# A change to a kernel

A Trainium2 kernel in Tile for eight cores. Each change is traced through the code before it is run; then its result is given, and at the end why.

## The inputs

From the reference program:

~~~python
kernel_name = 'mk_adaln_ffn_d1_seqx_r4_e3c43f'
~~~

The reference program's inputs, by name, type and shape, before any split over the cores:

~~~text
x: bfloat16 [16, 256, 512]
cond_2048: bfloat16 [16, 512]
L0_cond_W_emb: bfloat16 [512, 1024]
L0_cond_b_emb: bfloat16 [1024]
L0_cond_g_norm: bfloat16 [512]
L0_cond_W_qkv: bfloat16 [512, 1536]
L0_cond_g_q: bfloat16 [32]
L0_cond_g_k: bfloat16 [32]
L0_cond_W_out: bfloat16 [512, 512]
L0_ffn_w_fc: bfloat16 [2048, 512]
L0_ffn_w_proj: bfloat16 [512, 2048]
~~~

## The kernel

This version passes the check below.

~~~python
import ml_dtypes
import numpy as np
from concourse import mybir
import concourse.bass as bass
from concourse.libnrt import ArmIdentity
from concourse.kernels.custom_comms.operand import get_peer_info
BF = mybir.dt.bfloat16
F32 = mybir.dt.float32
ALU = mybir.AluOpType
ACT = mybir.ActivationFunctionType
AX = mybir.AxisListType
ALL8 = ("core_a", "core_b", "hbm")
GROUPS = [list(range(8))]
EPS = 1e-6
LOGIT_SAFE = 64.0
CLIP = (128.0 - 1e-6) / 128.0
def input_shard_spec():
    return {
        "x": (ALL8, None, None),
        "cond_2048": (ALL8, None),
        "L0_ffn_w_fc": (ALL8, None),
        "L0_ffn_w_proj": (None, ALL8),
    }
def kernel(tc, ins, outs):
    nc = tc.nc
    x_d, cond_d = ins["x"], ins["cond_2048"]
    wemb_d, bemb_d, gn_d = ins["L0_cond_W_emb"], ins["L0_cond_b_emb"], ins["L0_cond_g_norm"]
    wqkv_d, gq_d, gk_d, wout_d = ins["L0_cond_W_qkv"], ins["L0_cond_g_q"], ins["L0_cond_g_k"], ins["L0_cond_W_out"]
    wfc_d, wproj_d = ins["L0_ffn_w_fc"], ins["L0_ffn_w_proj"]
    out_d = outs[0]
    const_np = np.zeros((128, 288), np.float32)
    const_np[:, 0:128] = np.eye(128)
    for p in range(128):
        const_np[p, 128 + p // 32] = 1.0 / 32
        for u in range(4):
            const_np[32 * u + p // 32, 160 + p] = 1.0
    const_d = nc.inline_tensor(const_np.astype(ml_dtypes.bfloat16), name="consts")
    def follow(later, earlier):
        tc.add_manual_dep(later.ins, earlier.ins.name, mybir.DependencyInfo(mybir.DependencyClass.NoSync, mybir.DependencyReason.DATA), reason="issue order")
    with tc.sbuf_pool(name="sb", bufs=1) as sb, tc.sbuf_pool(name="wk", bufs=2) as wk, tc.sbuf_pool(name="w1", bufs=1) as w1, tc.psum_pool(name="ps", bufs=2) as ps:
        with tc.manual_schedule(engines={mybir.EngineType.PE}):
            nc.scalar.preload_act_table_set("natural_log_exp_and_others")
            small = sb.tile([20, 128], BF, name="small")
            gsm = sb.tile([2, 128], BF, name="gsm")
            consts = sb.tile([128, 288], BF, name="consts_sb")
            xt = sb.tile([128, 4, 512], BF, name="xt")
            wemb = sb.tile([128, 4, 1024], BF, name="wemb", tag="early")
            wqkv = sb.tile([128, 4, 1536], BF, name="wqkv")
            wfp = sb.tile([128, 2, 1024], BF, name="wfp")
            wout = sb.tile([128, 4, 512], BF, name="wout")
            wemb_v = wemb_d[:, :].rearrange("(c p) n -> p c n", p=128)
            wqkv_v = wqkv_d[:, :].rearrange("(c p) n -> p c n", p=128)
            x_v = x_d[:, :, :].rearrange("b (t p) d -> p b t d", p=128)
            nc.sync.dma_start(out=xt[:, 0:2, :], in_=x_v[:, 0])
            nc.sync.dma_start(out=xt[:, 2:4, :], in_=x_v[:, 1])
            nc.sync.dma_start(out=wemb[:, 0:3, :], in_=wemb_v[:, 0:3, :])
            nc.sync.dma_start(out=consts[:, 0:128], in_=const_d[:, 0:128])
            nc.sync.dma_start(out=small[0:8, :], in_=cond_d[:, :].rearrange("b (c p) -> (b c) p", p=128))
            nc.sync.dma_start(out=small[8:16, :], in_=bemb_d[:].rearrange("(c p) -> c p", p=128))
            nc.sync.dma_start(out=small[16:20, :], in_=gn_d[:].rearrange("(c p) -> c p", p=128))
            nc.sync.dma_start(out=wemb[:, 3:4, :], in_=wemb_v[:, 3:4, :])
            nc.sync.dma_start(out=wqkv[:, :, 0:256], in_=wqkv_v[:, :, 0:256])
            nc.sync.dma_start(out=wqkv[:, :, 512:768], in_=wqkv_v[:, :, 512:768])
            nc.sync.dma_start(out=gsm[0:1, :].rearrange("o (r d) -> o r d", r=4), in_=gq_d[:].unsqueeze(0).unsqueeze(0).broadcast_to((1, 4, 32)))
            nc.sync.dma_start(out=gsm[1:2, :].rearrange("o (r d) -> o r d", r=4), in_=gk_d[:].unsqueeze(0).unsqueeze(0).broadcast_to((1, 4, 32)))
            nc.sync.dma_start(out=consts[:, 128:288], in_=const_d[:, 128:288])
            nc.sync.dma_start(out=wfp[:, 0, :].rearrange("p (a b) -> p a b", a=2), in_=wfc_d[:, :].rearrange("(a p) d -> p a d", p=128))
            nc.sync.dma_start(out=wfp[:, 1, :].rearrange("p (a b) -> p a b", a=4), in_=wproj_d[:, :].rearrange("(a p) d -> p a d", p=128))
            for col, n in ((1024, 512), (256, 256), (768, 256)):
                nc.sync.dma_start(out=wqkv[:, :, col:col + n], in_=wqkv_v[:, :, col:col + n])
            nc.sync.dma_start(out=wout[:], in_=wout_d[:, :].rearrange("(c p) n -> p c n", p=128))
            ident = consts[:, 0:128]
            blk = consts[:, 128:160]
            sel = consts[:, 160:288]
            ones = sb.tile([128, 512], BF, name="ones")
            nc.vector.memset(ones[:], 1.0)
            onesf = sb.tile([128, 128], F32, name="onesf")
            nc.vector.memset(onesf[:], 1.0)
            epst = sb.tile([128, 1], F32, name="epst")
            nc.vector.memset(epst[:], EPS)
            halfn = sb.tile([128, 4], F32, name="halfn")
            nc.gpsimd.memset(halfn[:], -0.5)
            p_warm = ps.tile([128, 1024], F32, name="p_warm", tag="big")
            def warm(n, src):
                for _ in range(n):
                    nc.tensor.matmul(p_warm[:, 0:256], ones[:, 0:128], src[:, 0:256], start=True, stop=True)
            ssq = sb.tile([128, 4], F32, name="ssq")
            rx = sb.tile([128, 4], F32, name="rx")
            xs = sb.tile([128, 4, 512], BF, name="xs")
            for b in range(2):
                for t in (2 * b, 2 * b + 1):
                    junk = w1.tile([128, 512], BF, name="junk", tag="junk")
                    nc.scalar.activation(junk[:], xt[:, t, :], ACT.Square, accum_out=ssq[:, t:t + 1])
                bs = slice(2 * b, 2 * b + 2)
                nc.scalar.activation(rx[:, bs], ssq[:, bs], ACT.Ln, bias=epst[:], scale=1.0 / 512)
                nc.scalar.activation(rx[:, bs], rx[:, bs], ACT.Exp, scale=-0.5)
                for t in (2 * b, 2 * b + 1):
                    nc.vector.tensor_scalar(xs[:, t, :], xt[:, t, :], rx[:, t:t + 1], None, ALU.mult)
                if b == 0:
                    warm(24, ones)
                    p_small = ps.tile([128, 20], BF, name="p_small", tag="sm")
                    nc.tensor.transpose(p_small[:], small[0:20, :], ident[0:20, 0:20])
                    condT = sb.tile([128, 8], BF, name="condT")
                    nc.vector.tensor_copy(condT[:], p_small[:, 0:8])
                    smT = sb.tile([128, 20], F32, name="smT")
                    nc.vector.tensor_copy(smT[:], p_small[:])
            xm = sb.tile([128, 4, 512], BF, name="xm")
            p_xa = ps.tile([128, 2, 512], BF, name="p_xa", tag="mid")
            p_xb = ps.tile([128, 512], BF, name="p_xb", tag="sm")
            p_xc = ps.tile([128, 512], BF, name="p_xc", tag="big")
            p_xv = [p_xa[:, 0, :], p_xa[:, 1, :], p_xb[:], p_xc[:]]
            def x_trans(b):
                for t in (2 * b, 2 * b + 1):
                    for c in range(4):
                        nc.tensor.transpose(p_xv[c][:, t * 128:(t + 1) * 128], xs[:, t, c * 128:(c + 1) * 128], ident)
            cond_v = condT[:].rearrange("p (b c) -> p c b", b=2)
            p_s1 = ps.tile([128, 8, 2], F32, name="p_s1", tag="sm")
            p_s2 = ps.tile([128, 8, 2], F32, name="p_s2", tag="mid")
            ss0 = sb.tile([128, 8, 2], F32, name="ss0")
            ss = sb.tile([128, 8, 2], F32, name="ss")
            x_trans(0)
            for j in range(8):
                for c in range(3):
                    nc.tensor.matmul(p_s1[:, j, :], wemb[:, c, j * 128:(j + 1) * 128], cond_v[:, c, :], start=(c == 0), stop=(c == 2))
            x_trans(1)
            nc.vector.tensor_tensor(ss0[:], p_s1[:], smT[:, 8:16].unsqueeze(2).broadcast_to((128, 8, 2)), ALU.add)
            for j in range(8):
                nc.tensor.matmul(p_s2[:, j, :], wemb[:, 3, j * 128:(j + 1) * 128], cond_v[:, 3, :], start=True, stop=True)
            nc.vector.tensor_tensor(ss[:], p_s2[:], ss0[:], ALU.add)
            aa = sb.tile([128, 4, 2], F32, name="aa")
            nc.vector.scalar_tensor_tensor(aa[:], ss[:, 0:4, :], 1.0, smT[:, 16:20].unsqueeze(2).broadcast_to((128, 4, 2)), ALU.add, ALU.mult)
            warm(12, xs[:, 3, :])
            for c, b in ((0, 0), (0, 1), (3, 0), (3, 1), (1, 0), (1, 1), (2, 0), (2, 1)):
                bt = slice(b * 256, (b + 1) * 256)
                if c < 3:
                    nc.vector.tensor_scalar(xm[:, c, bt], p_xv[c][:, bt], aa[:, c, b:b + 1], ss[:, 4 + c, b:b + 1], ALU.mult, ALU.add)
                else:
                    nc.scalar.activation(xm[:, c, bt], p_xv[c][:, bt], ACT.Identity, scale=aa[:, c, b:b + 1], bias=ss[:, 4 + c, b:b + 1])
            asum = sb.tile([128, 2], F32, name="asum")
            allsum = sb.tile([1, 8, 2], F32, name="allsum")
            gam = sb.tile([128, 2], F32, name="gam")
            thr = sb.tile([128, 2], F32, name="thr")
            nthr = sb.tile([128, 2], F32, name="nthr")
            wT = sb.tile([128, 2, 1024], BF, name="wT")
            wall = [sb.tile([128, 8, 1024], BF, name=f"wall{i}") for i in range(2)]
            def w_abs():
                junkw = w1.tile([128, 1024], BF, name="junkw", tag="junk")
                nc.vector.tensor_reduce(asum[:, 0:1], wfp[:, 0, :], AX.X, ALU.add, apply_absolute_value=True)
                nc.scalar.activation(junkw[:], wfp[:, 1, :], ACT.Abs, accum_out=asum[:, 1:2])
            def w_sum():
                p_as = ps.tile([128, 2], F32, name="p_as", tag="sm")
                nc.tensor.matmul(p_as[:], onesf[:], asum[:], start=True, stop=True)
                mysum = sb.tile([1, 2], F32, name="mysum")
                nc.vector.tensor_copy(mysum[:], p_as[0:1, :])
                with tc.collective(replica_groups=GROUPS, shared_outs=[allsum[:]], sems=1) as cc:
                    (recv,) = cc.sems
                    inc = cc.remote_dma_broadcast_einops(allsum[:], mysum[:], remote_sem=recv, repeat="R p f -> S p R f")
                    cc.wait_inc(recv, inc, acquire=[allsum[:]])
            def w_thr():
                p_gm = ps.tile([128, 8, 2], F32, name="p_gm", tag="sm")
                nc.tensor.matmul(p_gm[:].rearrange("p a b -> p (a b)"), onesf[0:1, :], allsum[:].rearrange("p a b -> p (a b)"), start=True, stop=True)
                gsum = sb.tile([128, 2], F32, name="gsum")
                nc.vector.tensor_reduce(gsum[:], p_gm[:].rearrange("p a b -> p b a"), AX.X, ALU.add)
                nc.vector.tensor_scalar(gam[:], gsum[:], 1.0 / (2048 * 512), None, ALU.mult)
                nc.vector.tensor_scalar(thr[:], gam[:], EPS, 0.5, ALU.add, ALU.mult)
                nc.vector.tensor_scalar(nthr[:], thr[:], -1.0, None, ALU.mult)
            def w_ternary(i):
                eng = nc.gpsimd
                neg = wk.tile([128, 1024], BF, name="neg", tag="hc")
                eng.tensor_scalar(neg[:], wfp[:, i, :], nthr[:, i:i + 1], None, ALU.is_lt)
                pos = wk.tile([128, 1024], BF, name="pos", tag="hh")
                eng.tensor_scalar(pos[:], wfp[:, i, :], thr[:, i:i + 1], None, ALU.is_gt)
                return pos, neg
            def w_sub(pn):
                wtn = wk.tile([128, 1024], BF, name="wtn", tag="hT")
                nc.gpsimd.tensor_tensor(wtn[:], pn[0][:], pn[1][:], ALU.subtract)
                return wtn
            def w_trans(i, wtn):
                p_w = ps.tile([128, 1024], BF, name="p_w", tag="mid")
                if i == 0:
                    for c in range(4):
                        for a in range(2):
                            nc.tensor.transpose(p_w[:, c * 256 + a * 128:c * 256 + (a + 1) * 128], wtn[:, a * 512 + c * 128:a * 512 + (c + 1) * 128], ident)
                    nc.vector.tensor_copy(wT[:, i, :], p_w[:])
                else:
                    for c in range(2):
                        for a in range(4):
                            nc.tensor.transpose(p_w[:, c * 512 + a * 128:c * 512 + (a + 1) * 128], wtn[:, a * 256 + c * 128:a * 256 + (c + 1) * 128], ident)
                    nc.vector.tensor_copy(wT[:, i, :], p_w[:])
            def w_send(i):
                with tc.collective(replica_groups=GROUPS, shared_outs=[wall[i][:]], sems=1) as cc:
                    (recv,) = cc.sems
                    inc = cc.remote_dma_broadcast_einops(wall[i][:], wT[:, i, :], remote_sem=recv, repeat="R p f -> S p R f")
                    cc.wait_inc(recv, inc, acquire=[wall[i][:]])
            qT = sb.tile([128, 4, 512], BF, name="qT")
            kT = sb.tile([128, 4, 512], BF, name="kT")
            vt = sb.tile([128, 4, 512], BF, name="vt")
            oT = sb.tile([128, 4, 512], BF, name="oT")
            pvs = {}
            def v_mm(t, tag, cs=(0, 1, 2, 3)):
                if 0 in cs:
                    pvs[t] = ps.tile([128, 512], F32, name="p_v", tag=tag)
                for c in cs:
                    nc.tensor.matmul(pvs[t][:], xm[:, c, t * 128:(t + 1) * 128], wqkv[:, c, 1024:1536], start=(c == 0), stop=(c == 3))
            def v_copy(t, act=False):
                if act:
                    nc.scalar.copy(vt[:, t, :], pvs[t][:])
                else:
                    nc.vector.tensor_copy(vt[:, t, :], pvs[t][:])
            raws, rss = {}, {}
            pqs = {}
            def qk_a(g, parts=(0, 1)):
                if 0 in parts:
                    raws[g] = sb.tile([128, 2, 512], BF, name=f"raw{g}"), wk.tile([128, 2, 512], BF, name="sq")
                    pqs[g] = ps.tile([128, 2, 512], F32, name="p_q", tag="big")
                for i in parts:
                    col = i * 512 + g * 128
                    for c in (0, 1, 3, 2):
                        nc.tensor.matmul(pqs[g][:, i, :], wqkv[:, c, col:col + 128], xm[:, c, :], start=(c == 0), stop=(c == 2))
            def qk_r(g):
                rw, sq = raws[g]
                nc.scalar.copy(rw[:], pqs[g][:])
                nc.vector.tensor_tensor(sq[:], rw[:], rw[:], ALU.mult)
            def qk_copy(g, i):
                nc.vector.tensor_copy(raws[g][0][:, i, :], pqs[g][:, i, :])
            def qk_square(g):
                rw, sq = raws[g]
                nc.vector.tensor_tensor(sq[:], rw[:], rw[:], ALU.mult)
            def qk_m(gs):
                n = 64 * len(gs)
                p_ms = ps.tile([128, 512], F32, name="p_ms", tag="sm")
                for u in range(2 * len(gs)):
                    nc.tensor.matmul(p_ms[32 * u:32 * u + 32, :], blk, raws[gs[u // 2]][1][:, u % 2, :], start=True, stop=True, tile_position=(0, 32 * u))
                lnm = wk.tile([128, 512], F32, name="lnm", tag="h")
                nc.scalar.activation(lnm[0:n, :], p_ms[0:n, :], ACT.Ln, bias=epst[0:n, :])
                rs = wk.tile([128, 512], BF, name="rs")
                nc.scalar.activation(rs[0:n, :], lnm[0:n, :], ACT.Exp, scale=-0.5)
                for k, g in enumerate(gs):
                    rss[g] = rs, 2 * k
            def qk_b(g):
                rs, u0 = rss[g]
                pbs = [ps.tile([128, 512], F32, name="p_b", tag="mid") for i in range(2)]
                for i in range(2):
                    r = slice(32 * (u0 + i), 32 * (u0 + i) + 32)
                    nc.tensor.matmul(pbs[i][:], sel[r, :], rs[r, :], start=True, stop=True, tile_position=(32 * (u0 + i), 0))
                nc.vector.tensor_tensor(qT[:, g, :], raws[g][0][:, 0, :], pbs[0][:], ALU.mult)
                nc.vector.scalar_tensor_tensor(kT[:, g, :], raws[g][0][:, 1, :], gqk[:], pbs[1][:], ALU.mult, ALU.mult)
            gqk = sb.tile([128, 1], F32, name="gqk")
            def gains():
                p_g = ps.tile([128, 2], BF, name="p_g", tag="sm")
                nc.tensor.transpose(p_g[:], gsm[:], ident[0:2, 0:2])
                gT = sb.tile([128, 2], F32, name="gT")
                nc.vector.tensor_copy(gT[:], p_g[:])
                nc.vector.tensor_tensor(gqk[:], gT[:, 0:1], gT[:, 1:2], ALU.mult)
                gqkb = sb.tile([128, 1], BF, name="gqkb")
                nc.vector.tensor_copy(gqkb[:], gqk[:])
                return gqkb
            def logit_flag(gqkb):
                p_gr = ps.tile([1, 128], F32, name="p_gr", tag="sm")
                nc.tensor.matmul(p_gr[:], gqkb[:], ident, start=True, stop=True)
                gmax = sb.tile([1, 1], F32, name="gmax")
                nc.vector.tensor_reduce(gmax[:], p_gr[:], AX.X, ALU.max, apply_absolute_value=True)
                flag = sb.tile([1, 1], mybir.dt.int32, name="flag")
                nc.vector.tensor_scalar(flag[:], gmax[:], LOGIT_SAFE / 32.0 ** 0.5, None, ALU.is_gt)
                return flag
            def spin(n):
                p_sp = ps.tile([128, 1024], F32, name="p_sp", tag="big")
                for _ in range(n):
                    nc.tensor.matmul(p_sp[:, 0:512], ident, ones[:], start=True, stop=True)
            live = {}
            def L(b, g, hps=(0, 1)):
                for hp in hps:
                    p_l = ps.tile([128, 2, 2, 256], F32, name="p_l", tag="big")
                    for kt in range(2):
                        k0 = b * 256 + kt * 128
                        for j2 in range(2):
                            j = hp * 2 + j2
                            r = slice(32 * j, 32 * j + 32)
                            nc.tensor.matmul(p_l[:, j2, kt, :], kT[r, g, k0:k0 + 128], qT[r, g, b * 256:(b + 1) * 256], start=True, stop=True, tile_position=(32 * j, 0))
                    pt = wk.tile([128, 2, 2, 256], BF, name=f"pt{hp}", bufs=3)
                    exp_ops.append(nc.scalar.activation(pt[:], p_l[:], ACT.Exp, scale=32.0 ** -0.5))
                    live.setdefault((b, g), []).append(pt)
            exp_ops = []
            def P(b, g, fill=0):
                pts = live.pop((b, g))
                p_o = ps.tile([128, 2, 256], F32, name="p_o", tag="sm")
                for _ in range(fill):
                    nc.tensor.matmul(p_o[:].rearrange("p a b -> p (a b)"), ident, ones[:], start=True, stop=True)
                for z in range(2):
                    for kt in range(2):
                        for j in range(4):
                            r = slice(32 * j, 32 * j + 32)
                            h = 4 * g + j
                            w = vt[:, 2 * b + kt, h * 32:(h + 1) * 32] if z == 0 else ones[:, 0:32]
                            nc.tensor.matmul(p_o[r, z, :], w, pts[j // 2][:, j % 2, kt, :], start=(kt == 0), stop=(kt == 1), tile_position=(0, 32 * j))
                pos[b, g] = p_o
            pos, lnd = {}, {}
            def P_ln(b, g):
                lnd[b, g] = lns = wk.tile([128, 256], F32, name="lns")
                nc.scalar.activation(lns[:], pos[b, g][:, 1, :], ACT.Ln)
            def P_rec(b, g):
                rec = wk.tile([128, 256], F32, name="rec")
                exp_ops.append(nc.scalar.activation(rec[:], lnd[b, g][:], ACT.Exp, scale=-1.0))
                nc.vector.tensor_tensor(oT[:, g, b * 256:(b + 1) * 256], rec[:], pos[b, g][:, 0, :], ALU.mult)
            qTf, kTf, oTf, vtf = (a[:].rearrange("p c n -> p (c n)") for a in (qT, kT, oT, vt))
            def attend_with_max(last):
                with tc.For_i(0, 2) as b, tc.For_i(0, 4) as g:
                    base = g * 512 + b * 256
                    qkh = w1.tile([32, 4, 2, 256], BF, name="qkh", tag="junk")
                    for j in range(4):
                        r = slice(32 * j, 32 * j + 32)
                        nc.scalar.copy(qkh[:, j, 0, :], qTf[r, bass.ds(base, 256)])
                        nc.vector.tensor_copy(qkh[:, j, 1, :], kTf[r, bass.ds(base, 256)])
                    vh = w1.tile([128, 2, 128], BF, name="vh", tag="junkm")
                    for kt in range(2):
                        nc.vector.tensor_copy(vh[:, kt, :], vtf[:, bass.ds(b * 1024 + g * 128 + kt * 512, 128)])
                    for qt in range(2):
                        p_ls = [ps.tile([128, 2, 256], F32, name="p_lm", tag="mid") for u in range(2)]
                        for j in range(4):
                            nc.tensor.matmul(p_ls[j // 2][:, j % 2, :], qkh[:, j, 0, qt * 128:(qt + 1) * 128], qkh[:, j, 1, :], start=True, stop=True)
                        mx = wk.tile([128, 3, 4], F32, name="mx")
                        for u in range(2):
                            nc.vector.tensor_reduce(mx[:, 0, 2 * u:2 * u + 2], p_ls[u][:], AX.X, ALU.max)
                        nc.vector.tensor_scalar(mx[:, 0, :], mx[:, 0, :], -(32.0 ** -0.5), None, ALU.mult)
                        pe = wk.tile([128, 4, 256], BF, name="pe", tag="pt0", bufs=3)
                        for j in range(4):
                            nc.scalar.activation(pe[:, j, :], p_ls[j // 2][:, j % 2, :], ACT.Exp, scale=32.0 ** -0.5, bias=mx[:, 0, j:j + 1], accum_out=mx[:, 1, j:j + 1])
                        nc.vector.reciprocal(mx[:, 2, :], mx[:, 1, :])
                        p_t = ps.tile([128, 8, 128], BF, name="p_tm", tag="mid")
                        for u in range(8):
                            nc.tensor.transpose(p_t[:, u, :], pe[:, u // 2, (u % 2) * 128:(u % 2 + 1) * 128], ident)
                        for u in range(2):
                            nc.scalar.copy(last[u][:, :, :, qt * 128:(qt + 1) * 128], p_t[:, 4 * u:4 * u + 4, :].rearrange("p (a b) n -> p a b n", a=2))
                        p_o = ps.tile([128, 4, 32], F32, name="p_om", tag="sm")
                        for u in range(8):
                            nc.tensor.matmul(p_o[:, u // 2, :], last[u // 4][:, u // 2 % 2, u % 2, qt * 128:(qt + 1) * 128], vh[:, u % 2, (u // 2) * 32:(u // 2 + 1) * 32], start=(u % 2 == 0), stop=(u % 2 == 1))
                        om = wk.tile([128, 4, 32], BF, name="om")
                        nc.vector.tensor_tensor(om[:], p_o[:], mx[:, 2, :].unsqueeze(2).broadcast_to((128, 4, 32)), ALU.mult)
                        p_ot = ps.tile([128, 128], BF, name="p_ot", tag="mid")
                        nc.tensor.transpose(p_ot[:], om[:].rearrange("p a b -> p (a b)"), ident)
                        nc.vector.tensor_copy(oTf[:, bass.ds(base + qt * 128, 128)], p_ot[:])
            for c in range(4):
                nc.gpsimd.tensor_tensor(wout[:, c, c * 128:(c + 1) * 128], wout[:, c, c * 128:(c + 1) * 128], ident, ALU.add)
            xhT = sb.tile([128, 4, 512], BF, name="xhT")
            mv1 = sb.tile([128, 4, 2], F32, name="mv1")
            r1 = sb.tile([128, 4], F32, name="r1")
            s1 = sb.tile([128, 4], F32, name="s1")
            xhs = {}
            def rstd(out, var, scale, gamma):
                nc.gpsimd.tensor_scalar(out, var, scale, EPS, ALU.mult, ALU.add)
                nc.gpsimd.tensor_tensor(out, out, halfn[:, 0:1], ALU.pow)
                nc.gpsimd.tensor_tensor(out, out, gamma, ALU.mult)
            def absmax(ga):
                nc.vector.tensor_scalar(ga[:, 0:1], ga[:, 2:3], CLIP, ga[:, 3:4], ALU.mult, ALU.max)
                nc.vector.tensor_scalar(ga[:, 1:2], ga[:, 0:1], -1.0, None, ALU.mult)
            def emit_y(t):
                p_y = ps.tile([128, 512], F32, name="p_y", tag="mid")
                for c in range(4):
                    nc.tensor.matmul(p_y[:], oT[:, c, t * 128:(t + 1) * 128], wout[:, c, :], start=(c == 0), stop=(c == 3))
                st = wk.tile([128, 6], F32, name="st")
                nc.vector.bn_stats(st[:], p_y[:])
                nc.vector.bn_aggr(mv1[:, t, :], st[:])
                rstd(s1[:, t:t + 1], mv1[:, t, 1:2], 1.0, gam[:, 0:1])
                xc = wk.tile([128, 512], BF, name="xc")
                ga = wk.tile([128, 4], F32, name="ga")
                nc.vector.tensor_scalar(xc[:], p_y[:], mv1[:, t, 0:1], -1e30, ALU.subtract, ALU.max, accum_out=ga[:, 2:3])
                junkm = w1.tile([128, 512], BF, name="junkm", tag="junkm")
                nc.vector.tensor_scalar(junkm[:], xc[:], -CLIP, -1e30, ALU.mult, ALU.max, accum_out=ga[:, 3:4])
                absmax(ga)
                if t not in xhs:
                    xhs[t] = wk.tile([128, 512], BF, name="xh")
                xh = xhs[t]
                nc.vector.tensor_scalar(xh[:], xc[:], ga[:, 0:1], ga[:, 1:2], ALU.min, ALU.max)
            def y_trans(t):
                p_t = ps.tile([128, 4, 128], BF, name="p_t", tag="mid")
                for c in range(4):
                    nc.tensor.transpose(p_t[:, c, :], xhs[t][:, c * 128:(c + 1) * 128], ident)
                nc.scalar.copy(xhT[:, :, t * 128:(t + 1) * 128], p_t[:])
            wfcv = wall[0][:].rearrange("p r (c o) -> p r c o", c=4)
            wprv = wall[1][:].rearrange("p r (c o) -> p r c o", c=2)
            pieces = [(0, 0, 512), (1, 0, 512), (2, 0, 256), (2, 256, 512), (3, 0, 256), (3, 256, 512)]
            gat = [sb.tile([128, 8, c1 - c0], BF, name=f"gat{k}", tag=("gat0", "gat1", "gat2", "gat3", "early", "gat5")[k]) for k, (_, c0, c1) in enumerate(pieces)]
            res = sb.tile([128, 4, 512], BF, name="res")
            out_v = out_d[:, :, :].rearrange("(r b) (t p) d -> p b t r d", b=2, p=128)
            hst, hhs, hTs, pfs = {}, {}, {}, {}
            def fc(t, half):
                if half == 0:
                    hst[t] = wk.tile([128, 2, 1024], BF, name="h"), wk.tile([128, 2], F32, name="hs")
                h, hs = hst[t]
                p_h = ps.tile([128, 2, 512], F32, name="p_h", tag="big")
                for q in range(2):
                    r = (half * 2 + q) * 2
                    for c in range(4):
                        nc.tensor.matmul(p_h[:, q, :].rearrange("p (a b) -> p a b", a=2), xhT[:, c, t * 128:(t + 1) * 128], wfcv[:, r:r + 2, c, :], start=(c == 0), stop=(c == 3))
                gl = nc.scalar.activation(h[:, half, :], p_h[:].rearrange("p a b -> p (a b)"), ACT.Gelu, scale=s1[:, t:t + 1], accum_out=hs[:, half:half + 1])
                for e in exp_ops[-2:]:
                    follow(gl, e)
                if half == 0:
                    return
                m2 = wk.tile([128, 1], F32, name="m2")
                nc.vector.tensor_scalar(m2[:], hs[:, 0:1], hs[:, 1:2], 1.0 / 2048, ALU.add, ALU.mult)
                hc = wk.tile([128, 2048], BF, name="hc")
                ga = wk.tile([128, 4], F32, name="ga2")
                nc.vector.tensor_scalar(hc[:], h[:].rearrange("p a b -> p (a b)"), m2[:], -1e30, ALU.subtract, ALU.max, accum_out=ga[:, 2:3])
                junkm = w1.tile([128, 2048], BF, name="junkm2", tag="junkm")
                nc.vector.tensor_scalar(junkm[:], hc[:], -CLIP, -1e30, ALU.mult, ALU.max, accum_out=ga[:, 3:4])
                absmax(ga)
                hh = wk.tile([128, 2048], BF, name="hh")
                nc.vector.tensor_scalar(hh[:], hc[:], ga[:, 0:1], ga[:, 1:2], ALU.min, ALU.max)
                hhs[t] = hh, hc
            s2 = sb.tile([128, 4], F32, name="s2")
            def var(t):
                vs = wk.tile([128, 1], F32, name="vs")
                junk2 = w1.tile([128, 2048], BF, name="junk2", tag="junk")
                nc.scalar.activation(junk2[:], hhs[t][1][:], ACT.Square, accum_out=vs[:])
                rstd(s2[:, t:t + 1], vs[:], 1.0 / 2048, gam[:, 1:2])
            def T(t):
                hh = hhs[t][0]
                hTs[t] = hT = wk.tile([128, 16, 128], BF, name="hT")
                for q in range(2):
                    p_t = ps.tile([128, 8, 128], BF, name="p_t2", tag="mid")
                    for c in range(8):
                        nc.tensor.transpose(p_t[:, c, :], hh[:, (q * 8 + c) * 128:(q * 8 + c + 1) * 128], ident)
                    nc.scalar.copy(hT[:, q * 8:(q + 1) * 8, :], p_t[:])
            def proj(t, half):
                if half == 0:
                    pfs[t] = ps.tile([128, 512], F32, name="p_f", tag="sm")
                for c in range(8 * half, 8 * half + 8):
                    nc.tensor.matmul(pfs[t][:], hTs[t][:, c, :], wprv[:, c // 2, c % 2, :], start=(c == 0), stop=(c == 15))
                if half == 1:
                    fold(t, 0, 512)
                    ship([t])
            def proj_cols(t, c0, c1):
                pf = ps.tile([128, 512], F32, name="p_f", tag="sm")
                for c in range(16):
                    nc.tensor.matmul(pf[:, 0:c1 - c0], hTs[t][:, c, :], wprv[:, c // 2, c % 2, c0:c1], start=(c == 0), stop=(c == 15))
                pfs[t] = pf
                fold(t, c0, c1)
            def fold(t, c0, c1):
                nc.vector.scalar_tensor_tensor(res[:, t, c0:c1], pfs[t][:, 0:c1 - c0], s2[:, t:t + 1], xt[:, t, c0:c1], ALU.mult, ALU.add)
            def ship(ks):
                cc = box[0]
                for arm in tc.SwitchCoreId([mybir.EngineType.Pool, mybir.EngineType.SP], n=128):
                    rank = arm.logical % 8
                    base = arm.logical - rank
                    peer = get_peer_info(arm.pa, _pa_of(base))
                    for k in ks:
                        t, c0, c1 = pieces[k]
                        if rank == 0:
                            total = 0
                            for r in range(1, 8):
                                pr = get_peer_info(_pa_of(base + r), arm.pa)
                                total += bin(pr.peer_dma_mask).count("1")
                            cc.wait_entry_barrier(synchronizes=[gat[k][:]])
                            nc.sync.dma_start(out=out_v[:, t // 2, t % 2, 0, c0:c1], in_=res[:, t, c0:c1])
                            cc.wait_inc(cc.sems[k], total, acquire=[gat[k][:, 1:8, :]])
                            nc.sync.dma_start(out=out_v[:, t // 2, t % 2, 1:8, c0:c1], in_=gat[k][:, 1:8, :])
                        else:
                            local = cc.sems[4 + k] if k > 1 else None
                            cc.remote_dma(gat[k][:, rank, :], res[:, t, c0:c1], remote_sem=cc.sems[k], local_sem=local, pid=peer.peer_pid, routing_id=peer.peer_routing_id, dma_engine_mask=peer.peer_dma_mask)
                    if rank and ks[-1] == 5:
                        for k in range(2, 6):
                            t, c0, c1 = pieces[k]
                            cc.wait_inc(cc.sems[4 + k], bin(peer.peer_dma_mask).count("1"), acquire_for_writing=[res[:, t, c0:c1]], block_collective=True)
            box = []
            with tc.manual_schedule(engines={mybir.EngineType.Activation, mybir.EngineType.DVE}):
                w_abs()
                qk_a(0)
                w_sum()
                gqkb = gains()
                qk_r(0)
                qk_a(1)
                qk_r(1)
                qk_m([0])
                flag = logit_flag(gqkb)
                qk_a(2)
                qk_b(0)
                qk_r(2)
                qk_m([1])
                qk_a(3, (0,))
                L(0, 0, (0,))
                qk_copy(3, 0)
                w_thr()
                wt0 = w_sub(w_ternary(0))
                qk_a(3, (1,))
                qk_copy(3, 1)
                qk_square(3)
                L(0, 0, (1,))
                qk_b(1)
                v_mm(0, "sm", (0, 1))
                qk_m([2, 3])
                v_mm(0, "sm", (2, 3))
                v_copy(0)
                L(0, 1)
                qk_b(2)
                L(1, 0, (0,))
                v_mm(1, "sm")
                v_copy(1)
                L(1, 0, (1,))
                qk_b(3)
                L(0, 2, (0,))
                P(0, 0)
                P_ln(0, 0)
                L(0, 2, (1,))
                P_rec(0, 0)
                P(0, 1)
                P_ln(0, 1)
                L(0, 3, (0,))
                P_rec(0, 1)
                v_mm(2, "mid")
                v_copy(2)
                L(0, 3, (1,))
                v_mm(3, "mid")
                v_copy(3)
                P(1, 0)
                P_ln(1, 0)
                w_trans(0, wt0)
                w_send(0)
                L(1, 1, (0,))
                P_rec(1, 0)
                P(0, 2)
                L(1, 1, (1,))
                P_ln(0, 2)
                P(0, 3)
                P_ln(0, 3)
                unsafe = nc.values_load(flag[0:1, 0:1], min_val=0, max_val=1)
                L(1, 2, (0,))
                P_rec(0, 2)
                P_rec(0, 3)
                L(1, 2, (1,))
                P(1, 1)
                P_ln(1, 1)
                emit_y(0)
                L(1, 3, (0,))
                P_rec(1, 1)
                wt1 = w_sub(w_ternary(1))
                L(1, 3, (1,))
                P(1, 2)
                P_ln(1, 2)
                P_rec(1, 2)
                emit_y(1)
                y_trans(0)
                last = live[1, 3]
                with tc.If(unsafe == 1):
                    attend_with_max(last)
                    emit_y(0)
                    emit_y(1)
                    y_trans(0)
                P(1, 3)
                P_ln(1, 3)
                P_rec(1, 3)
                nc.scalar.preload_act_table_set("gelu_and_others")
                fc(0, 0)
                w_trans(1, wt1)
                w_send(1)
                y_trans(1)
                fc(0, 1)
                emit_y(2)
                fc(1, 0)
                y_trans(2)
                fc(1, 1)
                with tc.collective(replica_groups=GROUPS, shared_outs=[g[:] for g in gat], sems=10) as cc:
                    box.append(cc)
                    fc(2, 0)
                    T(0)
                    emit_y(3)
                    var(0)
                    fc(2, 1)
                    T(1)
                    proj(0, 0)
                    y_trans(3)
                    proj(0, 1)
                    var(1)
                    fc(3, 0)
                    fc(3, 1)
                    T(2)
                    proj(1, 0)
                    proj(1, 1)
                    var(2)
                    proj_cols(2, 0, 256)
                    T(3)
                    proj_cols(2, 256, 512)
                    ship([2, 3])
                    var(3)
                    proj_cols(3, 0, 256)
                    proj_cols(3, 256, 512)
                    ship([4, 5])
_PA = {}
def _pa_of(logical):
    if not _PA:
        for k in range(128):
            a = ArmIdentity(k, n=128)
            _PA[a.logical] = a.pa
    return _PA[logical]
~~~

## The check

Each version is built for the chip and then run in the instruction-level simulator with its race detector on. The run must end, and the outputs must be finite and agree with the reference within bounds. A version can fail by a data race, a semaphore race, a deadlock, NaN or inf, wrong values, a read of memory that it has not written, or a refusal by the build. The simulator fills memory that was never written with NaN and refuses most reads of bytes that still belong to an earlier tile. Tile gives a tile its slot at its first write; tiles of one tag take their slots in the order in which the code first writes them, while other ready work may be reordered; a deadlock over slots is found when the kernel is built. The race detector takes semaphore waits and drains, with what follows from them, as order. Queue order serves between TensorE's matmuls and transposes, except in the row-tile case below; on another engine it does not order a compute instruction's write after an earlier compute instruction's read, whatever the distance. It also counts as data races, when nothing orders them, two engines on one PSUM bank and 32-partition quadrant, reads included; two matmuls from different row tiles of one tiling mode into one bank and quadrant; and two Pool instructions in which different Q7 cores both read or both write the same 16 partitions, the cores being counted from each operand's start partition. A wait on an engine's compute instruction covers its earlier compute instructions. Most reads of SBUF or PSUM bytes last written under another tensor's name are refused, padding included.

## Change 1, to the kernel above

~~~diff
--- before.py
+++ after.py
@@ -197,9 +197,11 @@
             vt = sb.tile([128, 4, 512], BF, name="vt")
             oT = sb.tile([128, 4, 512], BF, name="oT")
             pvs = {}
-            def v_mm(t, tag, cs=(0, 1, 2, 3)):
+            def v_mm(t, tag, cs=(0, 1, 2, 3), fill=0):
                 if 0 in cs:
                     pvs[t] = ps.tile([128, 512], F32, name="p_v", tag=tag)
+                for _ in range(fill):
+                    nc.tensor.matmul(pvs[t][:], ident, ones[:], start=True, stop=True)
                 for c in cs:
                     nc.tensor.matmul(pvs[t][:], xm[:, c, t * 128:(t + 1) * 128], wqkv[:, c, 1024:1536], start=(c == 0), stop=(c == 3))
             def v_copy(t, act=False):
@@ -208,21 +210,26 @@
                 else:
                     nc.vector.tensor_copy(vt[:, t, :], pvs[t][:])
             raws, rss = {}, {}
-            pqs = {}
+            pqs, pqw = {}, {}
             def qk_a(g, parts=(0, 1)):
                 if 0 in parts:
                     raws[g] = sb.tile([128, 2, 512], BF, name=f"raw{g}"), wk.tile([128, 2, 512], BF, name="sq")
-                    pqs[g] = ps.tile([128, 2, 512], F32, name="p_q", tag="big")
+                    if g == 3:
+                        pqs[g] = [ps.tile([128, 512], F32, name="p_q3", tag="mid")[:] for _ in range(2)]
+                    else:
+                        pq = ps.tile([128, 2, 512], F32, name="p_q", tag="big")
+                        pqs[g] = [pq[:, 0, :], pq[:, 1, :]]
+                        pqw[g] = pq
                 for i in parts:
                     col = i * 512 + g * 128
                     for c in (0, 1, 3, 2):
-                        nc.tensor.matmul(pqs[g][:, i, :], wqkv[:, c, col:col + 128], xm[:, c, :], start=(c == 0), stop=(c == 2))
+                        nc.tensor.matmul(pqs[g][i], wqkv[:, c, col:col + 128], xm[:, c, :], start=(c == 0), stop=(c == 2))
             def qk_r(g):
                 rw, sq = raws[g]
-                nc.scalar.copy(rw[:], pqs[g][:])
+                nc.scalar.copy(rw[:], pqw[g][:])
                 nc.vector.tensor_tensor(sq[:], rw[:], rw[:], ALU.mult)
             def qk_copy(g, i):
-                nc.vector.tensor_copy(raws[g][0][:, i, :], pqs[g][:, i, :])
+                nc.vector.tensor_copy(raws[g][0][:, i, :], pqs[g][i])
             def qk_square(g):
                 rw, sq = raws[g]
                 nc.vector.tensor_tensor(sq[:], rw[:], rw[:], ALU.mult)
@@ -315,7 +322,7 @@
                     for kt in range(2):
                         nc.vector.tensor_copy(vh[:, kt, :], vtf[:, bass.ds(b * 1024 + g * 128 + kt * 512, 128)])
                     for qt in range(2):
-                        p_ls = [ps.tile([128, 2, 256], F32, name="p_lm", tag="mid") for u in range(2)]
+                        p_ls = [ps.tile([128, 2, 256], F32, name="p_lm", tag="big") for u in range(2)]
                         for j in range(4):
                             nc.tensor.matmul(p_ls[j // 2][:, j % 2, :], qkh[:, j, 0, qt * 128:(qt + 1) * 128], qkh[:, j, 1, :], start=True, stop=True)
                         mx = wk.tile([128, 3, 4], F32, name="mx")
@@ -326,7 +333,7 @@
                         for j in range(4):
                             nc.scalar.activation(pe[:, j, :], p_ls[j // 2][:, j % 2, :], ACT.Exp, scale=32.0 ** -0.5, bias=mx[:, 0, j:j + 1], accum_out=mx[:, 1, j:j + 1])
                         nc.vector.reciprocal(mx[:, 2, :], mx[:, 1, :])
-                        p_t = ps.tile([128, 8, 128], BF, name="p_tm", tag="mid")
+                        p_t = ps.tile([128, 8, 128], BF, name="p_tm", tag="big")
                         for u in range(8):
                             nc.tensor.transpose(p_t[:, u, :], pe[:, u // 2, (u % 2) * 128:(u % 2 + 1) * 128], ident)
                         for u in range(2):
@@ -336,7 +343,7 @@
                             nc.tensor.matmul(p_o[:, u // 2, :], last[u // 4][:, u // 2 % 2, u % 2, qt * 128:(qt + 1) * 128], vh[:, u % 2, (u // 2) * 32:(u // 2 + 1) * 32], start=(u % 2 == 0), stop=(u % 2 == 1))
                         om = wk.tile([128, 4, 32], BF, name="om")
                         nc.vector.tensor_tensor(om[:], p_o[:], mx[:, 2, :].unsqueeze(2).broadcast_to((128, 4, 32)), ALU.mult)
-                        p_ot = ps.tile([128, 128], BF, name="p_ot", tag="mid")
+                        p_ot = ps.tile([128, 128], BF, name="p_ot", tag="big")
                         nc.tensor.transpose(p_ot[:], om[:].rearrange("p a b -> p (a b)"), ident)
                         nc.vector.tensor_copy(oTf[:, bass.ds(base + qt * 128, 128)], p_ot[:])
             for c in range(4):
@@ -354,9 +361,14 @@
                 nc.vector.tensor_scalar(ga[:, 0:1], ga[:, 2:3], CLIP, ga[:, 3:4], ALU.mult, ALU.max)
                 nc.vector.tensor_scalar(ga[:, 1:2], ga[:, 0:1], -1.0, None, ALU.mult)
             def emit_y(t):
-                p_y = ps.tile([128, 512], F32, name="p_y", tag="mid")
+                y_norm(t, y_mm(t))
+            def y_mm(t, p_y=None):
+                if p_y is None:
+                    p_y = ps.tile([128, 512], F32, name="p_y", tag="mid")
                 for c in range(4):
                     nc.tensor.matmul(p_y[:], oT[:, c, t * 128:(t + 1) * 128], wout[:, c, :], start=(c == 0), stop=(c == 3))
+                return p_y
+            def y_norm(t, p_y):
                 st = wk.tile([128, 6], F32, name="st")
                 nc.vector.bn_stats(st[:], p_y[:])
                 nc.vector.bn_aggr(mv1[:, t, :], st[:])
@@ -494,7 +506,7 @@
                 L(0, 1)
                 qk_b(2)
                 L(1, 0, (0,))
-                v_mm(1, "sm")
+                v_mm(1, "sm", fill=1)
                 v_copy(1)
                 L(1, 0, (1,))
                 qk_b(3)
@@ -510,52 +522,53 @@
                 v_mm(2, "mid")
                 v_copy(2)
                 L(0, 3, (1,))
+                w_trans(0, wt0)
+                w_send(0)
                 v_mm(3, "mid")
                 v_copy(3)
-                P(1, 0)
+                P(1, 0, 1)
                 P_ln(1, 0)
-                w_trans(0, wt0)
-                w_send(0)
                 L(1, 1, (0,))
                 P_rec(1, 0)
-                P(0, 2)
+                P(0, 2, 1)
                 L(1, 1, (1,))
                 P_ln(0, 2)
-                P(0, 3)
+                P(0, 3, 1)
                 P_ln(0, 3)
                 unsafe = nc.values_load(flag[0:1, 0:1], min_val=0, max_val=1)
                 L(1, 2, (0,))
                 P_rec(0, 2)
                 P_rec(0, 3)
                 L(1, 2, (1,))
-                P(1, 1)
+                P(1, 1, 2)
                 P_ln(1, 1)
                 emit_y(0)
                 L(1, 3, (0,))
                 P_rec(1, 1)
                 wt1 = w_sub(w_ternary(1))
+                P(1, 2, 2)
+                P_ln(1, 2)
                 L(1, 3, (1,))
-                P(1, 2)
-                P_ln(1, 2)
                 P_rec(1, 2)
-                emit_y(1)
+                y1 = y_mm(1)
                 y_trans(0)
                 last = live[1, 3]
                 with tc.If(unsafe == 1):
                     attend_with_max(last)
                     emit_y(0)
-                    emit_y(1)
+                    y_mm(1, y1)
                     y_trans(0)
                 P(1, 3)
+                y_norm(1, y1)
                 P_ln(1, 3)
                 P_rec(1, 3)
                 nc.scalar.preload_act_table_set("gelu_and_others")
                 fc(0, 0)
                 w_trans(1, wt1)
                 w_send(1)
+                emit_y(2)
                 y_trans(1)
                 fc(0, 1)
-                emit_y(2)
                 fc(1, 0)
                 y_trans(2)
                 fc(1, 1)
~~~

### Trace

1. Hunks in order.
 - `v_mm` gains `fill`: extra matmuls `ident` × `ones` into `pvs[t]`.
 - `qk_a`: for g == 3 the outputs become two `p_q3` tiles, [128,512] F32, tag "mid". Other groups keep one "big" tile, also stored in `pqw`.
 - `qk_r` reads `pqw[g]`; `qk_copy` reads `pqs[g][i]`.
 - `attend_with_max`: `p_lm`, `p_tm` and `p_ot` move from "mid" to "big".
 - `emit_y` is split into `y_mm`, with an optional tile, and `y_norm`.
 - Schedule: fills in `v_mm(1)` and five `P` calls. `w_trans(0)`/`w_send(0)` go before `v_mm(3)`. `P(1,2)` goes before `L(1,3,(1,))`. `y1` is held over the `If`, with `y_norm(1, y1)` after `P(1,3)`. `emit_y(2)` goes before `y_trans(1)`.

2. PSUM space. "big" holds up to 4 KiB (`p_q`, `p_l`, `p_h`) × 2 = 4 banks; "mid" 2 KiB × 2 = 2 banks; "sm" 2 banks. `p_q3` is 512 × 4 = 2048 bytes, one bank. The total stays at 8 banks. The tiles moved to "big" are 2048 bytes or less. No SBUF tile is added.

3. `v_mm(1, "sm", fill=1)`. The output is [128,512] F32, with stationary `ident` [128,128] bf16 and moving `ones` [128,512] bf16, so one bank and N=512. `ident` comes from the early `consts[:, 0:128]` load and `ones` from a memset. Does the filler leave a sum behind? The real group opens with `start=(c == 0)` on the same bank and all quadrants. The Trainium skill's PSUM page says that `first_mm` clears the bits and overwrites, and that matmuls complete in program order. Closed.

4. `P(..., fill)`. The filler writes all 512 columns of `p_o`. Then z=0, kt=0, j=0..3 writes `p_o[r, 0, :]` with `start=True` at (0,32j). At kt=1 it accumulates. At z=1 `start` clears the bits of the whole bank in that quadrant, but the z=0 group is already complete and its data stays. Could the filler and the column tiles count as different row tiles? Both contract over 128 partitions from row 0, so TensorE queue order serves. Every column of z=0 and z=1 is overwritten before `P_ln` reads it.

5. `p_q3` slots in "mid". `qk_b(0)` first-writes two `p_b`, slots A and B. `qk_a(3,(0,))` first-writes `p_q3[0]` in A after the DVE `qT` multiply read it. `qk_a(3,(1,))` first-writes `p_q3[1]` in B after the `kT` operation. Both reads precede `qk_copy(3, 0)` in the DVE order. `qk_b(1)` then needs A and B back: `qk_copy(3, 0)` and `qk_copy(3, 1)` come before it. No "mid" tile is first-written between the two parts, since `L` uses "big" and `w_thr` uses "sm". No cycle.
 `qk_b` uses row tiles at 0/32 or 64/96 in these banks. The next writer waits for the DVE reader, which waited for the matmul, so the order is by semaphore.

6. "big" after removing group 3: `p_q(0)`, `p_q(1)`, `p_q(2)`, then `L(0,0,(0,))` takes the slot of `p_q(1)`, released by `qk_r(1)`. `L(0,0,(1,))` takes that of `p_q(2)`, released by `qk_r(2)`. Both copies are earlier in ACT order. `qk_r` is called only for 0, 1 and 2, all of which have a `pqw` entry. `qk_copy(3, i)` writes both halves of `raws[3][0]` before `qk_square(3)`.

7. `w_trans(0)` before `v_mm(3)`. "mid" order is `p_v(2)`, `p_w`, `p_v(3)`; `v_copy(2)`, the `wT` copy and `v_copy(3)` follow in the same DVE order. Can the earlier DVE copy block something that `wt0` needs? `wt0` depends on `w_thr`, `w_ternary(0)` and the `allsum` collective. The DVE parts of that chain (`mysum`, `gsum`, `thr` and `nthr` among them) all come earlier. The collective order w_sum, w_send(0), w_send(1), final is kept on every core. Closed.

8. "sm" order of `P`: (0,0), (0,1), (1,0), (0,2), (0,3), (1,1), (1,2), (1,3). (1,0) needs `P_rec(0,0)`; (0,2) needs `P_rec(0,1)`; (0,3) needs `P_rec(1,0)`; (1,1) needs `P_rec(0,2)`; (1,2) needs `P_rec(0,3)`; (1,3) needs `P_rec(1,1)`. Each is issued earlier in code.
 Moving `P(1,2)` before `L(1,3,(1,))`: its inputs come from `L(1,2,(0,))` and `L(1,2,(1,))`, both earlier. With `bufs=3` per `pt`, `L(1,3)` needs the slots of (0,3), freed by `P(0,3)`. `live[1, 3]` holds two tiles when `last` is taken.

9. `y1` across the `If`. "mid": `emit_y(0)` p_y in A, `y1` in B, `y_trans(0)` p_t back in A once `y_norm(0)` has read it. `y1` stays live until `y_norm(1, y1)`. Inside the `If`, would the old pair of `p_lm` have needed both "mid" slots? Yes, but they are now "big". What is left in "mid" there is `emit_y(0)` p_y and then `y_trans(0)` p_t, one after the other in A. `y_mm(1, y1)` rewrites B with `start=(c == 0)`, on the same engine as the first write and with no read between. No slot deadlock.

10. `attend_with_max` in "big". Both slots are free once the exps of `L(1,3)` have read them. Per qt: `p_ls[0]`, `p_ls[1]` occupy both; `p_tm` takes one after the exps on `p_ls[0]` (j=0,1); `p_ot` takes the other after j=2,3; the next qt waits for the `last` copies and the `oTf` copy. All of those precede in ACT/DVE order. `p_om` is in "sm", where (1,1) and (1,2) are released. Each `p_ls` tile gets both 256-column halves, so `tensor_reduce` reads written bytes. All four logit matmuls use partitions 0–31, one row tile.

11. Value of tile 1. On the safe path `y_mm(1)` reads `oT[:, c, 128:256]`, batch 0, whose `P_rec(0,0..3)` are all issued before it. On the unsafe path `attend_with_max` rewrites `oT` and `y_mm(1, y1)` recomputes it. `y_norm(1, y1)` runs once afterwards, writing `mv1`, `s1` and `xhs[1]` before `y_trans(1)` and `fc(1,0)`. `P(1,3)` follows the `If` on both paths, with normalised probabilities in `last` on the unsafe one.

12. Tail. "mid": `p_w(1)` takes A after the `y_trans(0)` copy; `p_y(2)` takes B after `y_norm(1)`'s reads; `y_trans(1)` p_t takes A after the `wT` copy. "xh" has two slots: xh(2) reuses that of xh(0), whose transposes were issued before; xh(3) needs `y_trans(1)`, which precedes `emit_y(3)`. `emit_y(2)` reads batch 1 of `oT`, complete after `P_rec(1,3)`. The ACT order P_ln, P_rec, table preload, Gelu is kept, and `exp_ops` still ends with `P_rec(1,3)`.

13. Pool. `rstd` for tile 1 now comes after the `If`; its `gam`, `mv1` and `halfn` are long written, and all operands start at partition 0. The semaphores of the final collective and of `ship` are unchanged.

14. Weighing. No fault was found. The riskiest access is `y1`, kept in a "mid" slot over the `If`. It is closed by the `tag="big"` lines in `attend_with_max` and by `y_mm(1, y1)`, which refreshes the same tile before `y_norm`. The forecast is a pass; the remaining doubt lies in how a PSUM tile is carried over a conditional block.

Verdict before the run: it passes the check (chance of passing: 88 in 100).

### Result

The version passed the check.

## Why change 1 passed

A near version deadlocked:

~~~text
concourse.bass_interp.DeadlockException: Deadlock detected!
Tile p_lm_844 (needed by I-808, BassTileLoopBlock from kernel.py::314) is waiting for a slot of tag 'mid' of pool 'ps' (bufs=2); only 1 of that tag's slots is held (by p_y_796), but this control-flow block can't start until as many are free as its body uses.
If the tiles on a line above must be live at the same time, raise bufs= for their tag or give some of them another tag.
Core 0 deadlocked waiting for tile slot p_lm_844 (space=PSUM, bytes=262144, tag=Some("mid_ps_104")) in instruction I-808
[cut]
~~~

From that version to this one:

~~~diff
--- before.py
+++ after.py
@@ -323,5 +323,5 @@
                         nc.vector.tensor_copy(vh[:, kt, :], vtf[:, bass.ds(b * 1024 + g * 128 + kt * 512, 128)])
                     for qt in range(2):
-                        p_ls = [ps.tile([128, 2, 256], F32, name="p_lm", tag="mid") for u in range(2)]
+                        p_ls = [ps.tile([128, 2, 256], F32, name="p_lm", tag="big") for u in range(2)]
                         for j in range(4):
                             nc.tensor.matmul(p_ls[j // 2][:, j % 2, :], qkh[:, j, 0, qt * 128:(qt + 1) * 128], qkh[:, j, 1, :], start=True, stop=True)
@@ -334,5 +334,5 @@
                             nc.scalar.activation(pe[:, j, :], p_ls[j // 2][:, j % 2, :], ACT.Exp, scale=32.0 ** -0.5, bias=mx[:, 0, j:j + 1], accum_out=mx[:, 1, j:j + 1])
                         nc.vector.reciprocal(mx[:, 2, :], mx[:, 1, :])
-                        p_t = ps.tile([128, 8, 128], BF, name="p_tm", tag="mid")
+                        p_t = ps.tile([128, 8, 128], BF, name="p_tm", tag="big")
                         for u in range(8):
                             nc.tensor.transpose(p_t[:, u, :], pe[:, u // 2, (u % 2) * 128:(u % 2 + 1) * 128], ident)
@@ -344,5 +344,5 @@
                         om = wk.tile([128, 4, 32], BF, name="om")
                         nc.vector.tensor_tensor(om[:], p_o[:], mx[:, 2, :].unsqueeze(2).broadcast_to((128, 4, 32)), ALU.mult)
-                        p_ot = ps.tile([128, 128], BF, name="p_ot", tag="mid")
+                        p_ot = ps.tile([128, 128], BF, name="p_ot", tag="big")
                         nc.tensor.transpose(p_ot[:], om[:].rearrange("p a b -> p (a b)"), ident)
                         nc.vector.tensor_copy(oTf[:, bass.ds(base + qt * 128, 128)], p_ot[:])
~~~

The place most likely to break is `y1 = y_mm(1)`. It puts a `p_y` tile in a "mid" slot before `with tc.If(unsafe == 1):`, and that tile is read only by `y_norm(1, y1)` after the block. "mid" has two slots, so one is free at the loop in `attend_with_max`.

The near version's loop still allocated both `p_lm` tiles under tag="mid". Its message gives the deciding rule for this loop, whose body uses no "mid" tile that already holds a slot: the block cannot start until as many slots are free as its body uses. It names one slot held, by `p_y_796`, which is likely `y1`. The holder is released only after the `If`, so the build found a deadlock.

In this version `p_lm`, `p_tm` and `p_ot` carry tag="big". Both of those slots come free once the `L(1, 3)` exps have read their logits, and nothing in "big" is held across the block. In "mid" the `If` then uses the `p_y` of `emit_y(0)` and `p_t`, one after the other, and `y1`, which already holds its slot.

The value holds too: `y_mm(1, y1)` rewrites the same tile from the new `oT`, opening with `start=(c == 0)`, which by the Trainium skill's PSUM page overwrites. The unsafe path's values are not shown by any printed run.

On a chip. No chip run of this version is shown, and a pass in the simulator leaves that open.

The trace in hindsight. The forecast was right. Steps 9 and 10 decided it: `y1` holds one "mid" slot over the `If`, the old loop needed both, and "big" is free there. Step 14 named the same lines. The trace did not state that the block needs its slots free before it starts; the near version's message supplies that.

Step 11 is false in "with normalised probabilities in `last`": `pe` holds exponentials with the row maximum subtracted, and they are not divided by their sum. `mx[:, 2, :]` scales only `om`, and `P(1, 3)` divides by its own sum taken with `ones`. The conclusion stands.

Step 13 is false in saying that `mv1` is long written: `bn_aggr` writes `mv1[:, 1, :]` inside the same `y_norm(1, y1)`, just before `rstd` reads it, as step 11 implies. Tile orders that read after the write, so the conclusion stands.

The pass settles the doubt about carrying a PSUM tile over the conditional, for the slots in the build and for the path that ran.

To carry over. When a change keeps a tile live across an `If` or loop whose body uses no tile of that tag that already holds a slot, count the slots of its tag that the block's body uses against those left free, since such a block cannot start until that many are free.
